# Rescheduling, over PE, ACT and DVE, of the side work on PSUM banks 6 and 7 within the sixteen-step blocks of the attention loop

A Trainium2 kernel in raw Bass, reviewed for correctness before it was run.

## The reference

~~~python
import numpy as np
import jax
import jax.numpy as jnp
def _softmax(x, axis=-1):
    return jax.nn.softmax(x, axis=axis)
def _gelu(x):
    return jax.nn.gelu(x, approximate=True)
def _silu(x):
    return jax.nn.silu(x)
def _sigmoid(x):
    return jax.nn.sigmoid(x)
def _layernorm(x, axis=-1, eps=1e-05):
    m = jnp.mean(x, axis=axis, keepdims=True)
    v = jnp.var(x, axis=axis, keepdims=True)
    return (x - m) / jnp.sqrt(v + eps)
def _scatter_add(tgt, idx, src, axis=0):
    return tgt.at[idx].add(src)
def _segment_sum(src, seg, n):
    return jax.ops.segment_sum(src, seg, n)
kernel_name = 'mk_seq_preln_d1_jaxref_r8_15c86d'
def setup_inputs(seed: int=0):
    np.random.seed(seed)
    _w = jnp.asarray
    def _L0_attn_setup():
        import jax, jax.numpy as jnp
        import numpy as np
        DIM = 128
        DIM_INNER = 192
        BATCH = 4
        SEQ = 512
        def log_g(x):
            return jnp.where(x >= 0, jnp.log(jax.nn.relu(x) + 0.5), -jax.nn.softplus(-x))
        def associative_scan_log(log_coeffs, log_values):
            a_star = jnp.cumsum(log_coeffs, axis=1)
            log_h0_plus_b = jax.lax.cumlogsumexp(log_values - a_star, axis=1)
            return a_star + log_h0_plus_b
        def _reference_tuple_inner(x, W_hg, b_hg, W_out, b_out, h0):
            seq_len = x.shape[1]
            hg = jnp.einsum('bsd,ed->bse', x, W_hg) + b_hg
            hidden, gate = jnp.split(hg, 2, axis=-1)
            log_coeffs = -jax.nn.softplus(gate)
            log_z = -jax.nn.softplus(-gate)
            log_values = log_z + log_g(hidden)
            prev_log_hidden = jnp.broadcast_to(log_g(h0)[None, None, :], (x.shape[0], 1, h0.shape[0]))
            log_values = jnp.concatenate([prev_log_hidden, log_values], axis=1)
            log_coeffs = jnp.pad(log_coeffs, ((0, 0), (1, 0), (0, 0)))
            log_out = associative_scan_log(log_coeffs, log_values)
            out = jnp.exp(log_out[:, -seq_len:])
            next_hidden = out[:, -1:]
            next_log_hidden = log_out[:, -1:]
            y = jnp.einsum('bsd,ed->bse', out, W_out) + b_out
            return (y, next_hidden, next_log_hidden)
        key = jax.random.key(seed)
        ks = jax.random.split(key, 6)
        s_in = 1.0 / np.sqrt(DIM)
        s_out = 1.0 / np.sqrt(DIM_INNER)
        return {'x': jax.random.normal(ks[0], (BATCH, SEQ, DIM), jnp.float32), 'W_hg': jax.random.normal(ks[1], (2 * DIM_INNER, DIM), jnp.float32) * s_in, 'b_hg': jnp.zeros((2 * DIM_INNER,), jnp.float32), 'W_out': jax.random.normal(ks[2], (DIM, DIM_INNER), jnp.float32) * s_out, 'b_out': jnp.zeros((DIM,), jnp.float32), 'h0': jax.random.normal(ks[3], (DIM_INNER,), jnp.float32)}
    _L0_attn_in = _L0_attn_setup()
    def _L0_ffn_setup():
        import jax, jax.numpy as jnp
        import numpy as np
        B, S, D, H, E, F, K = (2, 128, 128, 16, 8, 512, 2)
        EPS = 1e-05
        def _layernorm(x, g, b):
            mu = jnp.mean(x, axis=-1, keepdims=True)
            var = jnp.mean(jnp.square(x - mu), axis=-1, keepdims=True)
            return (x - mu) * jax.lax.rsqrt(var + EPS) * g + b
        key = jax.random.key(seed)
        ks = jax.random.split(key, 12)
        w = lambda k, shape: jax.random.normal(k, shape, dtype=jnp.float32) * 0.02
        return {'x': jax.random.normal(ks[0], (B, S, D), dtype=jnp.float32), 'ln1_g': jnp.ones((D,), jnp.float32), 'ln1_b': jnp.zeros((D,), jnp.float32), 'ln2_g': jnp.ones((D,), jnp.float32), 'ln2_b': jnp.zeros((D,), jnp.float32), 'Wq': w(ks[1], (D, D)), 'Wk': w(ks[2], (D, D)), 'Wv': w(ks[3], (D, D)), 'Wo': w(ks[4], (D, D)), 'Wg': w(ks[5], (D, E)), 'W1': w(ks[6], (E, D, F)), 'b1': jnp.zeros((E, F), jnp.float32), 'W2': w(ks[7], (E, F, D)), 'b2': jnp.zeros((E, D), jnp.float32)}
    _L0_ffn_in = _L0_ffn_setup()
    _d = {'L0_attn_x': _L0_attn_in['x'], 'L0_attn_W_hg': _L0_attn_in['W_hg'], 'L0_attn_b_hg': _L0_attn_in['b_hg'], 'L0_attn_W_out': _L0_attn_in['W_out'], 'L0_attn_b_out': _L0_attn_in['b_out'], 'L0_attn_h0': _L0_attn_in['h0'], 'L0_ffn_ln1_g': _L0_ffn_in['ln1_g'], 'L0_ffn_ln1_b': _L0_ffn_in['ln1_b'], 'L0_ffn_ln2_g': _L0_ffn_in['ln2_g'], 'L0_ffn_ln2_b': _L0_ffn_in['ln2_b'], 'L0_ffn_Wq': _L0_ffn_in['Wq'], 'L0_ffn_Wk': _L0_ffn_in['Wk'], 'L0_ffn_Wv': _L0_ffn_in['Wv'], 'L0_ffn_Wo': _L0_ffn_in['Wo'], 'L0_ffn_Wg': _L0_ffn_in['Wg'], 'L0_ffn_W1': _L0_ffn_in['W1'], 'L0_ffn_b1': _L0_ffn_in['b1'], 'L0_ffn_W2': _L0_ffn_in['W2'], 'L0_ffn_b2': _L0_ffn_in['b2']}
    _x0 = _d['L0_attn_x']
    _d['L0_attn_x'] = jax.random.normal(jax.random.fold_in(jax.random.key(seed), 1), (32, 256, 128), dtype=_x0.dtype)
    del _x0
    return _d
def reference(L0_attn_x, L0_attn_W_hg, L0_attn_b_hg, L0_attn_W_out, L0_attn_b_out, L0_attn_h0, L0_ffn_ln1_g, L0_ffn_ln1_b, L0_ffn_ln2_g, L0_ffn_ln2_b, L0_ffn_Wq, L0_ffn_Wk, L0_ffn_Wv, L0_ffn_Wo, L0_ffn_Wg, L0_ffn_W1, L0_ffn_b1, L0_ffn_W2, L0_ffn_b2):
    def _L0_attn_ref(x, W_hg, b_hg, W_out, b_out, h0):
        import jax, jax.numpy as jnp
        import numpy as np
        DIM = 128
        DIM_INNER = 192
        BATCH = 4
        SEQ = 512
        def log_g(x):
            return jnp.where(x >= 0, jnp.log(jax.nn.relu(x) + 0.5), -jax.nn.softplus(-x))
        def associative_scan_log(log_coeffs, log_values):
            a_star = jnp.cumsum(log_coeffs, axis=1)
            log_h0_plus_b = jax.lax.cumlogsumexp(log_values - a_star, axis=1)
            return a_star + log_h0_plus_b
        def _reference_tuple_inner(x, W_hg, b_hg, W_out, b_out, h0):
            seq_len = x.shape[1]
            hg = jnp.einsum('bsd,ed->bse', x, W_hg) + b_hg
            hidden, gate = jnp.split(hg, 2, axis=-1)
            log_coeffs = -jax.nn.softplus(gate)
            log_z = -jax.nn.softplus(-gate)
            log_values = log_z + log_g(hidden)
            prev_log_hidden = jnp.broadcast_to(log_g(h0)[None, None, :], (x.shape[0], 1, h0.shape[0]))
            log_values = jnp.concatenate([prev_log_hidden, log_values], axis=1)
            log_coeffs = jnp.pad(log_coeffs, ((0, 0), (1, 0), (0, 0)))
            log_out = associative_scan_log(log_coeffs, log_values)
            out = jnp.exp(log_out[:, -seq_len:])
            next_hidden = out[:, -1:]
            next_log_hidden = log_out[:, -1:]
            y = jnp.einsum('bsd,ed->bse', out, W_out) + b_out
            return (y, next_hidden, next_log_hidden)
        return _reference_tuple_inner(x, W_hg, b_hg, W_out, b_out, h0)[0]
    def _L0_ffn_ref(x, ln1_g, ln1_b, ln2_g, ln2_b, Wq, Wk, Wv, Wo, Wg, W1, b1, W2, b2):
        import jax, jax.numpy as jnp
        import numpy as np
        B, S, D, H, E, F, K = (2, 128, 128, 16, 8, 512, 2)
        EPS = 1e-05
        def _layernorm(x, g, b):
            mu = jnp.mean(x, axis=-1, keepdims=True)
            var = jnp.mean(jnp.square(x - mu), axis=-1, keepdims=True)
            return (x - mu) * jax.lax.rsqrt(var + EPS) * g + b
        Bb, Ss, Dd = x.shape
        Dh = Dd // H
        h = _layernorm(x, ln1_g, ln1_b)
        q = (h @ Wq).reshape(Bb, Ss, H, Dh)
        k = (h @ Wk).reshape(Bb, Ss, H, Dh)
        v = (h @ Wv).reshape(Bb, Ss, H, Dh)
        scores = jnp.einsum('bqhd,bkhd->bhqk', q, k) / jnp.sqrt(jnp.float32(Dh))
        attn = jax.nn.softmax(scores, axis=-1)
        ctx = jnp.einsum('bhqk,bkhd->bqhd', attn, v).reshape(Bb, Ss, Dd)
        x = x + ctx @ Wo
        m = _layernorm(x, ln2_g, ln2_b)
        xt = m.reshape(-1, Dd)
        T = xt.shape[0]
        probs = jax.nn.softmax(xt @ Wg, axis=-1)
        wts, idx = jax.lax.top_k(probs, K)
        wts = wts / jnp.sum(wts, axis=-1, keepdims=True)
        h1 = jax.nn.gelu(jnp.einsum('td,edf->etf', xt, W1) + b1[:, None, :])
        ye = jnp.einsum('etf,efd->etd', h1, W2) + b2[:, None, :]
        sel = ye[idx, jnp.arange(T)[:, None], :]
        moe_out = jnp.sum(wts[..., None] * sel, axis=1).reshape(Bb, Ss, Dd)
        return x + moe_out
    x = L0_attn_x
    x = x + _L0_attn_ref(_layernorm(x, axis=-1), L0_attn_W_hg, L0_attn_b_hg, L0_attn_W_out, L0_attn_b_out, L0_attn_h0)
    x = x + _L0_ffn_ref(_layernorm(x, axis=-1), L0_ffn_ln1_g, L0_ffn_ln1_b, L0_ffn_ln2_g, L0_ffn_ln2_b, L0_ffn_Wq, L0_ffn_Wk, L0_ffn_Wv, L0_ffn_Wo, L0_ffn_Wg, L0_ffn_W1, L0_ffn_b1, L0_ffn_W2, L0_ffn_b2)
    return x
_drawn_inputs = setup_inputs
def setup_inputs(seed=0):
    import zlib
    import numpy as np
    out = dict(_drawn_inputs(seed))
    spreads = {'L0_attn_b_hg': (0.0, 0.1),
     'L0_attn_b_out': (0.0, 0.1),
     'L0_ffn_ln1_g': (1.0, 0.6),
     'L0_ffn_ln1_b': (0.0, 0.8),
     'L0_ffn_ln2_g': (1.0, 0.6),
     'L0_ffn_ln2_b': (0.0, 0.8),
     'L0_ffn_b1': (0.0, 0.8),
     'L0_ffn_b2': (0.0, 0.28)}
    factors = {'L0_attn_h0': 3.165,
     'L0_ffn_Wq': 8.0,
     'L0_ffn_Wk': 8.0,
     'L0_ffn_Wv': 3.4,
     'L0_ffn_Wo': 3.972,
     'L0_ffn_W1': 3.478,
     'L0_ffn_W2': 3.185}
    for name, (base, spread) in spreads.items():
        noise = np.random.default_rng([zlib.crc32(name.encode()), seed]).standard_normal(out[name].shape)
        drawn = base * np.exp(spread * noise) if base else spread * noise
        out[name] = jnp.asarray(drawn.astype(out[name].dtype))
    for name, factor in factors.items():
        out[name] = (out[name] * factor).astype(out[name].dtype)
    return out
~~~

## The kernel before

This version passed the check below.

Parts that the change does not touch are left out, as marked.

~~~python
from contextlib import ExitStack
import numpy as np
import concourse.bass as bass
from concourse import mybir
ALU = mybir.AluOpType
ACT = mybir.ActivationFunctionType
AX = mybir.AxisListType
F32 = mybir.dt.float32
F16 = mybir.dt.float16
I32 = mybir.dt.int32
U32 = mybir.dt.uint32
P = 128
D = 128
NB, SL = 32, 256
T = NB * SL
NT = T // P
NG = NT // 4
NO = NT // 8
DI = 192
HC = DI // 2
HK = 64
NCH = DI // HK
H, DH = 16, 8
NE, F = 8, 512
FC = F // P
BS = 256
SEQ0 = [0, 12, 24, NB]
NP = len(SEQ0) - 1
# ... lines 29 to 33 left out
NBLK = BLK0[-1]
HN = TILE0[1]
TAB0 = [0, 2 * SEQ0[1] * SL // BS - (NE - 1)] + BLK0[2:]
NTAB = max(t1 - t0 for t0, t1 in zip(TAB0, TAB0[1:]))
NCLEAR = -(-NBLK * BS // 512)
EPS = 1e-5
MUL = 32.0
BIG = 3.0e38
C_ID = 0
C_TRI = C_ID + P
C_KEY = C_TRI + P
C_END = C_KEY + NE
# ... lines 46 to 54 left out
def layer_kernel(nc, x, w_hg, b_hg, w_out, b_out, h0, g1, be1, g2, be2, wq, wk, wv, wo, wg, w1, b1,
# ... lines 56 to 58 left out
    xs = nc.dram_tensor("expert_in", (NBLK * BS, 2 * D), F16, kind="Internal").ap()
    ys = nc.dram_tensor("expert_out", (NBLK * BS, D), F32, kind="Internal").ap()
    hl_dram = nc.dram_tensor("qk_parts", (NB, P, 4, SL), F16, kind="Internal").ap()
    ctx = ExitStack()
    with ctx:
        def sb(name, shape, dt=F32):
            return ctx.enter_context(nc.sbuf_tensor(name, shape, dt))
        def sem(name):
            return ctx.enter_context(nc.semaphore(name))
        bank = [ctx.enter_context(nc.psum_tensor(f"bank{k}", [P, 512], F32)) for k in range(8)]
# ... lines 69 to 72 left out
        X = sb("X", [P, NT, D])
        HT = sb("HT", [P, T])
        HTS = HT[:, :].bitcast(F16).rearrange("p (c t) -> p c t", c=2)
        MH = HT[:, :].rearrange("p (n d) -> p n d", d=D)
        V32 = MH
        MHL = HT[:, :].bitcast(F16).rearrange("p (n d) -> p n d", d=2 * D)
        Z = sb("Z", [P, NT, D])
# ... lines 80 to 101 left out
        QK = [sb(f"QK{s}", [P, 4, 2, SL], F16) for s in range(4)]
        VA = [sb(f"VA{s}", [P, 16, 64]) for s in range(2)]
# ... lines 104 to 131 left out
        PT = [view(512) for _ in range(8)]
        CT = view(512).rearrange("p (a t) -> p a t", a=2)
# ... lines 134 to 136 left out
        CN = view(2 * D).rearrange("p (t d) -> p t d", t=2)
        CNT = view(SL)
# ... lines 139 to 141 left out
        MT = view(512)
# ... lines 143 to 158 left out
        XT = [wst[q // 2][:, BS * (q % 2):BS * (q % 2) + BS].bitcast(F16).rearrange("p (c t) -> p c t", c=2)
# ... lines 160 to 162 left out
        GH, GL = ([QK[s][:, 2 * k:2 * k + 2, :, :].rearrange("p a b t -> p (a b t)") for s in range(4)]
                  for k in range(2))
        YB = [view(2 * D).rearrange("p (h d) -> p h d", h=2) for _ in range(2)]
# ... lines 166 to 238 left out
        wo_done = sem("wo_done")
        x3_ready = sem("x3_ready")
        wst_in = [sem(f"wst_in{k}") for k in range(2)]
        wsplit = sem("wsplit")
# ... lines 243 to 249 left out
        rs_last = sem("rs_last")
        lg_read = sem("lg_read")
        cnt_read = sem("cnt_read")
        xh5a = sem("xh5a")
        xh5d = sem("xh5d")
        tp5 = sem("tp5")
        mt_ready = sem("mt_ready")
        mh_ready = sem("mh_ready")
        base_ready = sem("base_ready")
        lg_done = sem("lg_done")
        tot_ready = sem("tot_ready")
        cnt_sum = sem("cnt_sum")
# ... lines 262 to 265 left out
        route_done = sem("route_done")
        scattered = [sem(f"scattered{k}") for k in range(NP)]
        xt_in = [sem(f"xt_in{k}") for k in range(4)]
        x7_ready = sem("x7_ready")
        hi5_ready = sem("hi5_ready")
        b1_done = sem("b1_done")
        b1_added = sem("b1_added")
        w1_own = sem("w1_own")
        id_ready = sem("id_ready")
# ... lines 275 to 287 left out
        NPAR = 24
        ROUTE = [q + 4 for q in SEQ0[1:]]
        ROUTE0 = ROUTE[0]
        LAST = NO - 1
        def stats_at(b):
            return (b - 5) // 4 if b >= 5 and (b - 5) % 4 == 0 and (b - 5) // 4 < LAST else None
        def group_at(b):
            j, g = divmod(b, 4)
            return 2 * j + g if b >= 0 and g < 2 and j < LAST else None
        LEAD = 26
# ... lines 298 to 303 left out
        def used(eng, sem_, n):
            if not isinstance(n, int) or n >= 1:
                eng.wait_ge(sem_, n)
        def part_of(tile):
# ... lines 308 to 324 left out
        def exists(b):
            return not isinstance(b, int) or 0 <= b < NBLK
        block = ctx.enter_context(nc.Block())
        @block.sync
# ... lines 329 to 437 left out
        def _(pool):
# ... lines 439 to 571 left out
            def moments5(j):
                T_, S_ = nc.gpsimd.tensor_tensor, nc.gpsimd.tensor_scalar
# ... lines 574 to 662 left out
            pool.wait_ge(base_ready, NO)
            for p in range(NP):
                pool.wait_ge(scattered[p], 32 * (TILE0[p + 1] - TILE0[p]))
            for part in range(NP):
                for s in range(2):
                    pool.wait_ge(yb_out[s], 16 * ((BLK0[part + 1] + 1 - s) // 2))
# ... lines 669 to 675 left out
        def _(act):
# ... lines 677 to 706 left out
            def gates(u):
                s, c, k = u % 3, u % NCH, u % 2
                H_, G_ = bank[2 * k][:, :], bank[2 * k + 1][:, :]
# ... lines 710 to 723 left out
                    last = nc.scalar.activation(Z[:, 4 * i + t, :], X[:, 4 * i + t, :], ACT.Identity,
                                                bias=nmr[j % 2][:, 0, k:k + 1], scale=rr[j % 2][:, 0, k:k + 1])
                last.then_inc(z_act, 1)
            def hi3(i):
                act.wait_ge(tp3, i + 1)
                if i >= 2:
                    act.wait_ge(qkv_done, i - 1)
                copy(htg[i % 2][:, 0, :], bank[6 + i % 2][:, :]).then_inc(ht_hi, 1)
            def parts3(i):
                s = i % 2
                act.wait_ge(qkv_done, i + 1)
                if i >= 2:
                    act.wait_ge(hl_out[s], 16 * (i // 2))
                for c in range(2):
                    last = nc.scalar.activation(hl[s][:, :, 2 * c, :],
                                                bank[3 * s + c][:, :].rearrange("p (b t) -> p b t", b=2),
                                                ACT.Identity, bias=bqkv[:, c:c + 1])
                last.then_inc(hi_ready, 1)
                copy(V32[:, 4 * i:4 * i + 4, :], bank[3 * s + 2][:, :].rearrange("p (n d) -> p n d", d=D))\
                    .then_inc(v3_ready, 1)
            act.wait_ge(scan_done, 2 * NCH * NO)
            for i in range(NG + 1):
                if i < NG:
                    zed(i)
                    hi3(i)
                if i >= 1:
                    parts3(i - 1)
            def exp_step(t):
                act.wait_ge(st_done, t + 1)
                if t >= 8:
                    act.wait_ge(pv_done, t // 4 - 1)
                nc.scalar.activation(PT[t % 8], bank[3 + t % 2][:, :], ACT.Exp, scale=DH ** -0.5)\
                    .then_inc(exp_done, 1)
            def max_evac(n):
                act.wait_ge(nmt_done, n + 1)
                if n >= 2:
                    act.wait_ge(nmt_in[(n - 2) % 4], 16 * ((n - 2) // 4 + 1))
                nc.scalar.activation(nmt[n % 2], bank[7][0:H, 0:SL], ACT.Copy, scale=1.0 / MUL)\
                    .then_inc(nmt_ready, 1)
            def ctx_evac(b):
                act.wait_ge(pv_done, 4 * b + 4)
                if b:
                    act.wait_ge(ctt_done, b)
                copy(CT, bank[5][:, :].rearrange("p (a t) -> p a t", a=2)).then_inc(ct_ready, 1)
            def cnt_evac(b):
                act.wait_ge(cnt_done, b + 1)
                nc.scalar.activation(CNT, bank[6][:, 0:SL], ACT.Identity, bias=bqkv[:, 2:3]).then_inc(cnt_ready, 1)
            def mt_evac(k):
                act.wait_ge(tp5, k + 1)
                if k:
                    act.wait_ge(lg_done, k)
                nc.scalar.activation(MT, bank[6][:, :], ACT.Identity, bias=aff[:, 3:4], scale=aff[:, 2:3])\
                    .then_inc(mt_ready, 1)
            def exp_gate(part):
                act.wait_ge(dif_ready, part + 1)
                n = TILE0[part + 1] - TILE0[part]
                nc.scalar.activation(w_2[:, 0:n], dif[:, 0:n], ACT.Exp).then_inc(exp6, 1)
            for s in range(2):
                act.wait_ge(hl_out[s], 16 * NG // 2)
            max_evac(0)
            for b in range(NB + 1):
                for c in range(16):
                    if b < NB:
                        exp_step(16 * b + c)
                    if c == 0 and group_at(b - 7) is not None:
                        mt_evac(group_at(b - 7))
                    for part in range(NP - 1):
                        if c == 2 and b == ROUTE[part] + 2:
                            exp_gate(part)
                    if b > 0 and c == 3:
                        ctx_evac(b - 1)
                    if b + 1 < NB and c == 9:
                        max_evac(b + 1)
                    if b > 0 and c == 10:
                        cnt_evac(b - 1)
            act.wait_ge(tab_ready, 1)
            def gelu(b, q):
                s = q % 2
                e = act.value_load(blke[0:1, bass.ds(b, 1)], min_val=0, max_val=NE - 1)
                act.wait_ge(up_done, b + 1)
                used(act, gl_ready, b - 1)
                for c in range(FC):
                    last = nc.scalar.activation(G32[s][:, BS * c:BS * c + BS],
                                                bank[2 + 2 * s + c // 2][:, BS * (c % 2):BS * (c % 2) + BS],
                                                ACT.Gelu_apprx_tanh, bias=b1s[:, bass.ds(e * FC + c, 1)])
                last.then_inc(gelu_done, 1)
                used(act, down_done, b - 3)
                act.wait_ge(gelu_done, b + 1)
                copy(GH[q][:, 0:2 * BS], G32[s][:, 0:2 * BS]).then_inc(gh_act, 1)
            def experts(b, q):
                if exists(b + 2):
                    gelu(b + 2, (q + 2) % 4)
            def normed_last():
                act.wait_ge(nmr5, 1)
                act.wait_ge(tp5, 2 * LAST - 2)
                act.wait_ge(mh_ready, LAST - 1)
                for t in range(4):
                    last = nc.scalar.activation(xh[LAST % 2][:, t, :], Z[:, 8 * LAST + t, :], ACT.Identity,
                                                bias=nmr[1][:, 0, t:t + 1], scale=rr[1][:, 0, t:t + 1])
                last.then_inc(xh5a, 1)
            def mt_last():
                for g in range(2):
                    act.wait_ge(tp5, 2 * LAST + g + 1)
                    nc.scalar.activation(MT_last[g], bank[g][:, :], ACT.Identity, bias=aff[:, 3:4],
                                         scale=aff[:, 2:3]).then_inc(mt_ready, 1)
            def hi_last():
                act.wait_ge(xh5a, 1)
                act.wait_ge(xh5d, 1)
                copy(octet(MHL, LAST)[:, :, 0:D], xh[LAST % 2][:, :, :]).then_inc(hi5_ready, 1)
            experts(-2, 2)
            experts(-1, 3)
            normed_last()
            experts(0, 0)
            mt_last()
            experts(1, 1)
            hi_last()
            blocks(act, 2, experts, next_part=lambda p: act.wait_ge(tab_ready, p + 1))
            exp_gate(NP - 1)
        @block.vector
        def _(dve):
            V = nc.vector
            count = [0]
            def own(ins):
                ins.then_inc(dve_own, 1)
                count[0] += 1
            def settled():
                dve.wait_ge(dve_own, count[0])
            def stats(j, buf):
                for t in range(8):
# ... lines 853 to 977 left out
            def max_chunk(u):
# ... lines 979 to 982 left out
                V.tensor_reduce(nmax[n % 2][:, :, 4 * j + g],
                                bank[u % 3][:, :].rearrange("p (q t) -> p q t", q=2),
                                AX.X, ALU.max, negate=True).then_inc(max_done, 1)
            def b1_add(k):
                dve.wait_ge(b1_done, k + 1)
                dve.wait_ge(more_in, 48)
                V.tensor_tensor(b1s[:, FC * k:FC * k + FC], b1s[:, FC * k:FC * k + FC],
                                bank[7][:, 256 + FC * k:256 + FC * k + FC], ALU.add).then_inc(b1_added, 1)
            def ctx_norm(b):
                dve.wait_ge(ctt_done, b + 1)
# ... lines 993 to 999 left out
            def ctx_add(b):
                dve.wait_ge(wo_done, b + 1)
                z2 = Z[:, 2 * b:2 * b + 2, :]
                V.tensor_tensor(z2, bank[7][:, 0:2 * D].rearrange("p (n d) -> p n d", d=D), z2, ALU.add)\
                    .then_inc(x3_ready, 1)
            def stat5(j, t):
                if t == 0:
                    dve.wait_ge(x3_ready, 4 * j + 4)
                    if j:
                        dve.wait_ge(norm5, j)
                last = V.bn_stats(mom[:, t, :], Z[:, 8 * j + t, :])
                if t == 7:
                    last.then_inc(st5, 1)
            def read_logits(k):
                dve.wait_ge(lg_done, k + 1)
                part = part_of(4 * k)
                g = k - GRP0[part]
                V.tensor_copy(lgs[part][:, 4 * NE * g:4 * NE * g + 4 * NE], bank[7][:, 288:288 + 4 * NE])\
                    .then_inc(lg_read, 1)
            def step(ins):
                own(ins)
# ... lines 1021 to 1025 left out
            def route(part):
# ... lines 1027 to 1032 left out
                of_blocks = slice(TAB0[part], TAB0[part + 1])
                sums = bank[1][:, 0:2 * NE] if part == NP - 1 else bank[7][:, 320:320 + 2 * NE]
                def over_e(v):
                    return v[:, :, None].broadcast_to([P, nt, NE])
                keys = cst[:, None, C_KEY:C_KEY + NE].broadcast_to([P, nt, NE])
                if part < NP - 1:
                    dve.wait_ge(lg_read, GRP0[part + 1])
                dve.wait_ge(ones_ready, 1)
                dve.wait_ge(more_in, 48)
                for src, oh, m, r in ((lg, oh1_, m1, r1), (l2_, oh2_, m2, r2)):
# ... lines 1043 to 1051 left out
                    yield
                    if src is lg:
                        step(V.scalar_tensor_tensor(l2_, oh1_, -BIG, lg, ALU.mult, ALU.add))
                        yield
# ... lines 1056 to 1065 left out
                dve.wait_ge(cnt_sum, part + 1)
                V.tensor_copy(cnts, sums).then_inc(cnt_read, 1)
                dve.wait_ge(cnt_read, part + 1)
                yield
                number, before = cnts[:, 0:NE], cnts[:, NE:2 * NE]
# ... lines 1071 to 1092 left out
                yield
                start = (0.0, endb[:, 2 * NE - 1:2 * NE], float(BLK0[NP - 1]))[part]
                step(V.tensor_tensor_scan(ends, ones[:, 0:ns], nblk[:, 0:ns], start, ALU.mult, ALU.add))
                yield
# ... lines 1097 to 1106 left out
                yield
                if part < NP - 1:
                    if part == 0:
                        step(V.tensor_scalar(rows, ends, float(BS), None, ALU.mult))
                        yield
                    limit = rows[:, NE * part:NE * part + NE]
                    after = begs[:, NE:] if part == 0 else begs[:, 0:NE]
                    step(V.scalar_tensor_tensor(shift, after, float(BS), limit, ALU.mult, ALU.subtract))
                    yield
                    step(V.tensor_tensor(by_expert(prd), by_expert(dst), limit[:, :, None].broadcast_to([P, NE, nt]),
                                         ALU.is_ge))
                    yield
                    step(V.tensor_tensor(by_expert(prd), by_expert(prd), shift[:, :, None].broadcast_to([P, NE, nt]),
                                         ALU.mult))
                    yield
                    step(V.tensor_tensor(dst, dst, prd, ALU.add))
                    yield
                if part == 0:
                    step(V.scalar_tensor_tensor(room, full, float(BS), number, ALU.mult, ALU.subtract))
                    yield
                    step(V.tensor_tensor(free, rows[:, NE:], room, ALU.subtract))
                    yield
                for q, (oh, df) in enumerate(((oh1_, d1f), (oh2_, d2f))):
                    step(V.tensor_tensor(by_tile(prd), by_tile(oh), by_expert(dst).rearrange("p e n -> p n e"), ALU.mult))
                    yield
                    step(V.tensor_reduce(df, by_tile(prd), AX.X, ALU.add))
                    yield
                    last = V.tensor_copy(idx[:, q, of_tiles], df)
                    if q == 0:
                        yield
                last.then_inc(idx_ready, 1)
                yield
                ends = (endb[0:1, 0:NE], endb[0:1, :], endl[0:1, :])[part]
                ne = 3 * NE if part == 1 else NE
                past = blkc[:, 0:nb * ne].rearrange("p (b e) -> p b e", e=ne)
                step(V.tensor_tensor(past, blkn[:, of_blocks, None].broadcast_to([1, nb, ne]),
                                     ends[:, None, :].broadcast_to([1, nb, ne]), ALU.is_ge))
                yield
                step(V.tensor_reduce(blkf[:, 0:nb], past, AX.X, ALU.add))
                yield
                if part == 1:
                    step(V.tensor_copy(blki[:, 0:nb], blkf[:, 0:nb]))
                    yield
                    V.tensor_scalar(blke[:, of_blocks], blki[:, 0:nb], NE - 1, None, ALU.bitwise_and)\
                        .then_inc(tab_ready, 1)
                else:
                    V.tensor_scalar(blke[:, of_blocks], blkf[:, 0:nb], float(NE - 1), None, ALU.min)\
                        .then_inc(tab_ready, 1)
                yield
                dve.wait_ge(exp6, part + 1)
                step(V.tensor_scalar(w_1, w_2, 1.0, None, ALU.add))
                yield
                step(V.reciprocal(wts[:, 0, of_tiles], w_1))
                yield
                V.tensor_tensor(wts[:, 1, of_tiles], w_2, wts[:, 0, of_tiles], ALU.mult).then_inc(route_done, 1)
                for done in (idx_ready, tab_ready, route_done):
                    dve.wait_ge(done, part + 1)
                yield
            routes = [route(part) for part in range(NP - 1)]
            for u in range(LEAD):
                max_chunk(u)
            for b in range(NB + 1):
                for c in range(16):
                    if 16 * b + c + LEAD < 16 * NB:
                        max_chunk(16 * b + c + LEAD)
                    if stats_at(b) is not None and c < 8:
                        stat5(stats_at(b), c)
                    if c == 5 and 2 <= b < 2 + NE:
                        if group_at(b - 7) is not None:
                            dve.wait_ge(lg_done, group_at(b - 7) + 1)
                        b1_add(b - 2)
                    if c == 6 and group_at(b - 7) is not None:
                        read_logits(group_at(b - 7))
                    for r0, rest in zip(ROUTE, routes):
                        if 16 * r0 + 6 <= 16 * b + c < 16 * r0 + 22 or 16 * r0 + 37 <= 16 * b + c < 16 * r0 + 78:
                            next(rest, None)
                            if 16 * b + c + LEAD >= 16 * NB:
                                next(rest, None)
                    if b == NB and c < 6:
                        if c == 0:
                            dve.wait_ge(x3_ready, NB - 1)
                            dve.wait_ge(norm5, LAST)
                        V.bn_stats(mom[:, c, :], Z[:, 8 * LAST + c, :])
                    if b > 0 and c == 6:
                        ctx_norm(b - 1)
                    if b > 0 and c == 13:
                        ctx_add(b - 1)
            for rest in routes:
                for _ in rest:
                    pass
            def split(b, q):
                dve.wait_ge(gelu_done, b + 1)
                used(dve, down_done, b - 3)
                V.tensor_copy(GH[q][:, 2 * BS:], G32[q % 2][:, 2 * BS:]).then_inc(gh_own, 1)
                dve.wait_ge(gh_act, b + 1)
                dve.wait_ge(gh_own, b + 1)
                V.tensor_tensor(GL[q], G32[q % 2], GH[q], ALU.subtract).then_inc(gl_ready, 1)
            def expert_of(b):
                return dve.value_load(blke[0:1, bass.ds(b, 1)], min_val=0, max_val=NE - 1)
            def y_out(b, s, e=None):
                if e is None:
                    e = expert_of(b)
                dve.wait_ge(down_done, b + 1)
                used(dve, yb_out[s], 8 * (b - s))
                parts = bank[6 + s][:, :].rearrange("p (h k d) -> p h k d", h=2, k=2)
                bias = b2b[:, bass.ds(e, 1), :].broadcast_to([P, 2, D])
                V.tensor_tensor(YB[s], parts[:, :, 1, :], bias, ALU.add).then_inc(y_own, 1)
                dve.wait_ge(y_own, b + 1)
                V.tensor_tensor(YB[s], parts[:, :, 0, :], YB[s], ALU.add).then_inc(yb_ready, 1)
            def experts(b, q):
                if exists(b - 1):
                    y_out(b - 1, (q + 1) % 2)
                if exists(b + 2):
                    split(b + 2, (q + 2) % 4)
            def offsets_last():
                s = LAST % 2
                dve.wait_ge(rs_last, 1)
                V.scalar_tensor_tensor(nmr[s][:, 0, :], mean[s][:, :], -1.0, rr[s][:, 0, :], ALU.mult, ALU.mult)\
                    .then_inc(nmr5, 1)
                dve.wait_ge(tp5, 2 * LAST - 2)
                dve.wait_ge(mh_ready, LAST - 1)
                for t in range(4, 8):
                    last = V.tensor_scalar(xh[s][:, t, :], Z[:, 8 * LAST + t, :], mean[s][:, t:t + 1],
                                           rr[s][:, 0, t:t + 1], ALU.subtract, ALU.mult)
                last.then_inc(xh5d, 1)
            def logits_last():
                dve.wait_ge(lg_done, 2 * NO)
                step(V.tensor_copy(lgs[NP - 1][:, -8 * NE:], bank[0][:, 0:8 * NE]))
                dve.wait_ge(lg_read, 2 * LAST)
            dve.wait_ge(x3_ready, NB)
            for t in range(6, 8):
                last = V.bn_stats(mom[:, t, :], Z[:, 8 * LAST + t, :])
            own(last)
            settled()
            moments(LAST, norm_last)
            rest = route(NP - 1)
            e = None
            for b in range(-2, 16):
                if b >= 1:
                    y_out(b - 1, (b - 1) % 2, e)
                if b >= 0:
                    e = expert_of(b)
                split(b + 2, (b + 2) % 4)
                if b == -2:
                    offsets_last()
                if b == 1:
                    logits_last()
                for _ in range({1: 2, 5: 5, 6: 0}.get(b, 3) if 1 <= b < 13 else 0):
                    next(rest)
            y_out(15, 1, e)
# ... lines 1257 to 1284 left out
        def _(pe):
# ... lines 1286 to 1416 left out
            def pv(G):
# ... lines 1418 to 1431 left out
                last.then_inc(pv_done, 1)
            def max_t(n):
                pe.wait_ge(max_done, 16 * n + 16)
                if n > 0:
                    pe.wait_ge(nmt_ready, n)
                    pe.wait_ge(x3_ready, max(n - 2, 0))
                for qt in range(2):
                    last = mm(bank[7][0:H, P * qt:P * qt + P], nmax[n % 2][:, qt, :], ident)
                last.then_inc(nmt_done, 1)
            def b1_shift(k, half):
                if half == 0:
                    pe.wait_ge(wst_in[k % 2], 16 * (k // 2 + 1))
                    pe.wait_ge(x3_ready, k + 1)
                for c in range(FC // 2 * half, FC // 2 * half + FC // 2):
                    last = mm(bank[7][:, 256 + FC * k + c:256 + FC * k + c + 1], wst[k % 2][:, P * c:P * c + P],
                              aff[:, 3:4])
                if half == 1:
                    last.then_inc(b1_done, 1)
            def ctx_t(b):
                pe.wait_ge(ct_ready, b + 1)
                if b:
# ... lines 1453 to 1457 left out
                last.then_inc(ctt_done, 1)
            def ctx_n(b):
                pe.wait_ge(cn_ready, b + 1)
                for qt in range(2):
                    last = nc.tensor.transpose(bank[6][:, P * qt:P * qt + P], CN[:, qt, :], ident)
                last.then_inc(cnt_done, 1)
            def ctx_o(b, more):
                pe.wait_ge(cnt_ready, b + 1)
                if more:
# ... lines 1467 to 1469 left out
                last.then_inc(wo_done, 1)
            def tp5_group(k):
                j, g = divmod(k, 2)
                pe.wait_ge(xh5, k + 1)
                transposes(bank[6], xh[j % 2], 4 * g).then_inc(tp5, 1)
            def logits(k, dst, mt, tiles=range(4)):
                if tiles[0] == 0:
                    pe.wait_ge(mt_ready, k + 1)
                for t in tiles:
                    last = mm(dst[:, NE * t:NE * t + NE], mt[:, P * t:P * t + P], wgs[:, :])
                if tiles[-1] == 3:
                    last.then_inc(lg_done, 1)
            def counts(part, dst):
                pe.wait_ge(tot_ready, part + 1)
                mm(dst[:, 0:NE], ones[:, 0:P], tot)
# ... lines 1485 to 1487 left out
            for u in range(LEAD):
                scores(0, u, False, True)
                if u == 17:
                    max_t(0)
            pe.wait_ge(lo_ready, NG)
            pe.wait_ge(v3_ready, NG)
            def expert_of(b):
                return pe.value_load(blke[0:1, bass.ds(b, 1)], min_val=0, max_val=NE - 1)
            def up_part(w, e, c):
                return w[:, bass.ds(e, 1), P * c:P * c + P].rearrange("p a f -> p (a f)")
            def up(b, q, e):
                for c in range(FC):
                    dst = bank[2 + 2 * (q % 2) + c // 2][:, BS * (c % 2):BS * (c % 2) + BS]
                    mm(dst, up_part(w1h, e, c), XT[q][:, 0, :], stop=False)
                    yield
                    mm(dst, up_part(w1h, e, c), XT[q][:, 1, :], start=False, stop=False)
                    yield
                    last = mm(dst, up_part(w1l, e, c), XT[q][:, 0, :], start=False)
                    if c < FC - 1:
                        yield
                last.then_inc(up_done, 1)
                yield
            def down(b, q, e):
                for h in range(2):
                    dst = bank[6 + q % 2][:, 2 * P * h:2 * P * h + 2 * P]
                    for c in range(FC):
                        x = slice(BS * c + P * h, BS * c + P * h + P)
                        w = w2p[:, bass.ds(e, 1), c, :, :].rearrange("p a k d -> p (a k d)")
                        mm(dst, GH[q][:, x], w, start=c == 0, stop=False)
                        yield
                        w = w2p[:, bass.ds(e, 1), c, 0, :].rearrange("p a d -> p (a d)")
                        last = mm(dst[:, 0:P], GL[q][:, x], w, start=False, stop=c == FC - 1)
                        if h == 0 or c < FC - 1:
                            yield
                last.then_inc(down_done, 1)
                yield
            known = {}
            def experts(b):
                q, u, qu = b % 4, b + 3, (b + 3) % 4
                for x in (u, b):
                    if exists(x) and x not in known:
                        known[x] = expert_of(x)
                ups, downs = [], []
                if exists(u):
                    pe.wait_ge(xt_in[qu], 4 * (u - qu) + 16)
                    used(pe, gelu_done, u - 1)
                    ups = up(u, qu, known[u])
                if exists(b):
                    pe.wait_ge(gl_ready, b + 1)
                    used(pe, yb_ready, b - 1)
                    downs = down(b, q, known.pop(b))
                for turn in range(12):
                    for _ in zip(range(1), ups):
                        pass
                    for _ in zip(range(1 + turn % 2), downs):
                        pass
                    if turn == 4 and exists(b + 4):
                        if b + 4 in TAB0:
                            pe.wait_ge(tab_ready, TAB0.index(b + 4) + 1)
                        known[b + 4] = expert_of(b + 4)
            for t in range(16 * NB + 16):
                b, c = t // 16, t % 16
                if b < NB:
                    scores(t, t + LEAD, True, t + LEAD < 16 * NB)
                if 16 * NB - LEAD <= t < 16 * NB:
                    warm(t)
                if c % 4 == 2 and 6 <= t < 16 * NB + 6:
                    pv((t - 6) // 4)
                if c < 2 and 2 <= b < 2 + NE:
                    b1_shift(b - 2, c)
                if c in (3, 4) and group_at(b - 7) is not None:
                    pe.wait_ge(x3_ready, b - 1)
                    pe.wait_ge(lg_read, group_at(b - 7))
                    logits(group_at(b - 7), bank[7][:, 288:288 + 4 * NE], MT, range(2 * c - 6, 2 * c - 4))
                for part in range(NP - 1):
                    if c == 3 and b == ROUTE[part] + 2:
                        pe.wait_ge(x3_ready, b - 1)
                        counts(part, bank[7][:, 320:320 + 2 * NE])
                if b > 0 and c == 5:
                    if group_at(b - 7) is not None:
                        pe.wait_ge(mt_ready, group_at(b - 7) + 1)
                    ctx_t(b - 1)
                if b + 1 < NB and c == 8:
                    if 2 <= b < 2 + NE:
                        pe.wait_ge(b1_added, b - 1)
                    if group_at(b - 7) is not None:
                        pe.wait_ge(lg_read, group_at(b - 7) + 1)
                    if b - 2 in ROUTE:
                        pe.wait_ge(cnt_read, ROUTE.index(b - 2) + 1)
                    max_t(b + 1)
                if b > 0 and c == 9:
                    ctx_n(b - 1)
                if b > 0 and c == 12:
                    ctx_o(b - 1, b + 1 < NB)
                if c == 13 and group_at(b - 6) is not None:
                    tp5_group(group_at(b - 6))
                if b == NB and c == 6:
                    pe.wait_ge(tab_ready, 1)
                    pe.wait_ge(max_done, 16 * NB)
                    pe.wait_ge(wsplit, 4 * NE)
                    experts(-3)
                if b == NB and c == 10:
                    experts(-2)
            pe.wait_ge(x3_ready, NB)
            experts(-1)
            experts(0)
            pe.wait_ge(xh5a, 1)
            transposes(bank[0], xh[LAST % 2], 0).then_inc(tp5, 1)
            pe.wait_ge(xh5d, 1)
            transposes(bank[1], xh[LAST % 2], 4).then_inc(tp5, 1)
            experts(1)
            pe.wait_ge(mt_ready, 2 * NO)
            for g in range(2):
                logits(2 * LAST + g, bank[0][:, 4 * NE * g:4 * NE * g + 4 * NE], MT_last[g])
            for b in range(2, NBLK):
                if b == 7:
                    counts(NP - 1, bank[1][:, 0:2 * NE])
                experts(b)
def kernel(**inputs):
    import concourse.bacc as bacc
    from concourse.bass_utils import run_bass_kernel_spmd
    a = {k: np.asarray(v) for k, v in inputs.items()}
    const, const_sel, const_blk = constants()
    arrays = {
        "x": a["L0_attn_x"],
        "w_hg": a["L0_attn_W_hg"].T,
        "b_hg": a["L0_attn_b_hg"].reshape(4, HC).T,
        "w_out": a["L0_attn_W_out"].T,
        "b_out": a["L0_attn_b_out"].reshape(1, D),
        "h0": a["L0_attn_h0"].reshape(2, HC).T,
        "g1": a["L0_ffn_ln1_g"].reshape(D, 1),
        "be1": a["L0_ffn_ln1_b"].reshape(D, 1),
        "g2": a["L0_ffn_ln2_g"].reshape(D, 1),
        "be2": a["L0_ffn_ln2_b"].reshape(D, 1),
        "wq": a["L0_ffn_Wq"],
        "wk": a["L0_ffn_Wk"],
        "wv": a["L0_ffn_Wv"],
        "wo": a["L0_ffn_Wo"],
        "wg": a["L0_ffn_Wg"],
        "w1": a["L0_ffn_W1"],
        "b1": a["L0_ffn_b1"].reshape(NE, FC, P).transpose(2, 0, 1).reshape(P, NE * FC),
        "w2": a["L0_ffn_W2"],
        "b2": a["L0_ffn_b2"],
        "const": const,
        "const_sel": const_sel,
        "const_blk": const_blk,
    }
    arrays = {k: np.ascontiguousarray(v) for k, v in arrays.items()}
    nc = bacc.Bacc("TRN2", target_bir_lowering=False, num_devices=1)
    args = [nc.dram_tensor(k, v.shape, mybir.dt.from_np(v.dtype), kind="ExternalInput").ap()
            for k, v in arrays.items()]
    args.append(nc.dram_tensor("out", (NB, SL, D), F32, kind="ExternalOutput").ap())
    layer_kernel(nc, *args)
    return run_bass_kernel_spmd(nc, [arrays], core_ids=[0]).results[0]["out"]
~~~

## The change

The change gathers the small PE jobs that run between the score matmuls (bias shift, group transposes, logits, counts, context transposes, max transposes, output projection) into four slots per block, at c = 0, 4, 8 and 12. The bank 7 reads on DVE for logits, bias and context output are grouped at c = 13, so PE needs one `x3_ready` wait at the start of a block instead of several waits spread through it. The transposes of a token group move into the block that consumes them, `mt_evac` follows at c = 2, and the logits are split between c = 4 and c = 12. The results are meant to stay the same, with fewer interruptions of the PE stream.

~~~diff
--- before.py
+++ after.py
@@ -784,9 +784,9 @@
             for b in range(NB + 1):
                 for c in range(16):
                     if b < NB:
                         exp_step(16 * b + c)
-                    if c == 0 and group_at(b - 7) is not None:
+                    if c == 2 and group_at(b - 7) is not None:
                         mt_evac(group_at(b - 7))
                     for part in range(NP - 1):
                         if c == 2 and b == ROUTE[part] + 2:
                             exp_gate(part)
@@ -1170,14 +1170,8 @@
                     if 16 * b + c + LEAD < 16 * NB:
                         max_chunk(16 * b + c + LEAD)
                     if stats_at(b) is not None and c < 8:
                         stat5(stats_at(b), c)
-                    if c == 5 and 2 <= b < 2 + NE:
-                        if group_at(b - 7) is not None:
-                            dve.wait_ge(lg_done, group_at(b - 7) + 1)
-                        b1_add(b - 2)
-                    if c == 6 and group_at(b - 7) is not None:
-                        read_logits(group_at(b - 7))
                     for r0, rest in zip(ROUTE, routes):
                         if 16 * r0 + 6 <= 16 * b + c < 16 * r0 + 22 or 16 * r0 + 37 <= 16 * b + c < 16 * r0 + 78:
                             next(rest, None)
                             if 16 * b + c + LEAD >= 16 * NB:
@@ -1186,10 +1180,14 @@
                         if c == 0:
                             dve.wait_ge(x3_ready, NB - 1)
                             dve.wait_ge(norm5, LAST)
                         V.bn_stats(mom[:, c, :], Z[:, 8 * LAST + c, :])
-                    if b > 0 and c == 6:
+                    if b > 0 and c == 5:
                         ctx_norm(b - 1)
+                    if c == 13 and group_at(b - 7) is not None:
+                        read_logits(group_at(b - 7))
+                    if c == 13 and 2 <= b < 2 + NE:
+                        b1_add(b - 2)
                     if b > 0 and c == 13:
                         ctx_add(b - 1)
             for rest in routes:
                 for _ in rest:
@@ -1552,37 +1550,40 @@
                 if 16 * NB - LEAD <= t < 16 * NB:
                     warm(t)
                 if c % 4 == 2 and 6 <= t < 16 * NB + 6:
                     pv((t - 6) // 4)
-                if c < 2 and 2 <= b < 2 + NE:
-                    b1_shift(b - 2, c)
-                if c in (3, 4) and group_at(b - 7) is not None:
-                    pe.wait_ge(x3_ready, b - 1)
-                    pe.wait_ge(lg_read, group_at(b - 7))
-                    logits(group_at(b - 7), bank[7][:, 288:288 + 4 * NE], MT, range(2 * c - 6, 2 * c - 4))
-                for part in range(NP - 1):
-                    if c == 3 and b == ROUTE[part] + 2:
+                if c == 0:
+                    if 0 < b <= NB:
                         pe.wait_ge(x3_ready, b - 1)
-                        counts(part, bank[7][:, 320:320 + 2 * NE])
-                if b > 0 and c == 5:
+                    if 3 <= b < 3 + NE:
+                        pe.wait_ge(b1_added, b - 2)
+                    if 2 <= b < 2 + NE:
+                        b1_shift(b - 2, 0)
+                        b1_shift(b - 2, 1)
                     if group_at(b - 7) is not None:
-                        pe.wait_ge(mt_ready, group_at(b - 7) + 1)
-                    ctx_t(b - 1)
-                if b + 1 < NB and c == 8:
-                    if 2 <= b < 2 + NE:
-                        pe.wait_ge(b1_added, b - 1)
+                        tp5_group(group_at(b - 7))
+                if c == 4:
+                    for part in range(NP - 1):
+                        if b == ROUTE[part] + 2:
+                            counts(part, bank[7][:, 320:320 + 2 * NE])
                     if group_at(b - 7) is not None:
-                        pe.wait_ge(lg_read, group_at(b - 7) + 1)
-                    if b - 2 in ROUTE:
-                        pe.wait_ge(cnt_read, ROUTE.index(b - 2) + 1)
-                    max_t(b + 1)
-                if b > 0 and c == 9:
-                    ctx_n(b - 1)
-                if b > 0 and c == 12:
-                    ctx_o(b - 1, b + 1 < NB)
-                if c == 13 and group_at(b - 6) is not None:
-                    tp5_group(group_at(b - 6))
-                if b == NB and c == 6:
+                        pe.wait_ge(lg_read, group_at(b - 7))
+                        logits(group_at(b - 7), bank[7][:, 288:288 + 4 * NE], MT, range(2))
+                    if b > 0:
+                        ctx_t(b - 1)
+                if c == 8:
+                    if b + 1 < NB:
+                        if b - 2 in ROUTE:
+                            pe.wait_ge(cnt_read, ROUTE.index(b - 2) + 1)
+                        max_t(b + 1)
+                    if b > 0:
+                        ctx_n(b - 1)
+                if c == 12:
+                    if b > 0:
+                        ctx_o(b - 1, b + 1 < NB)
+                    if group_at(b - 7) is not None:
+                        logits(group_at(b - 7), bank[7][:, 288:288 + 4 * NE], MT, range(2, 4))
+                if b == NB and c == 5:
                     pe.wait_ge(tab_ready, 1)
                     pe.wait_ge(max_done, 16 * NB)
                     pe.wait_ge(wsplit, 4 * NE)
                     experts(-3)
~~~

## The check

The check is the build for the chip, then a run in the instruction-level simulator with its race detector on. The run must end, and the outputs must be finite and agree with the reference within bounds. The ways it can end:

A. it passes
B. a data race: two accesses to the same memory (SBUF, PSUM or DRAM) that nothing orders, a PSUM bank conflict among them
C. a semaphore race: a wait that different increments can meet, or an increment or clear that is not ordered with a wait and can change what the wait sees
D. deadlock or hang: instructions wait on each other for ever, whether the build finds the cycle, the simulator stops, or the run times out
E. NaN or inf turns up in an output or on the way
F. wrong values: finite, but they differ from the reference by more than the check allows
G. a read of memory that was never written or still holds another tile's data, or an access out of bounds
H. the build refuses the kernel: no space, an operand or instruction that the hardware rules do not allow, or a check of the builder such as low-precision accumulation
I. the chip stops the program with an error

## The review, before the run

**Group schedule.** `group_at(b - 7)` gives group 0 at b = 7, 1 at 8, 2 at 11, 3 at 12, 4 at 15, 5 at 16, and so on to 10 at 27, 11 at 28, 12 at 31 and 13 at 32. All 14 groups still get one `tp5_group`, one `mt_evac`, two half `logits` and one `read_logits`. The final counts of `tp5`, `mt_ready`, `lg_done` and `lg_read` are unchanged.

**Bank 6.**
- `tp5_group` at c = 0 follows `ctx_o(b - 2)`, whose `cnt_ready` wait closes ACT's read in `cnt_evac`.
- `mt_evac` at c = 2 waits for `tp5`.
- `ctx_t` at c = 4 no longer has its own `mt_ready` wait, but the half `logits` just before it does (`if tiles[0] == 0`).
- `ctx_n` still waits for `cn_ready`. Safe.

**MT.** There is one buffer. `mt_evac(k)` waits for `lg_done >= k`, which the second half of the previous group raises. Safe.

**Bank 7.** The Trainium skill's page "PSUM — Partial Sum Buffer" says that two engines must not touch one bank and quadrant together, even on different columns. This makes the move of `b1_add` to c = 13 worth checking, because the only PE semaphore it waits for is `b1_done`, raised at PE c = 0.
- In the same DVE step, `max_chunk(16 * b + c + LEAD)` runs first. It needs the scores that PE issues at step c = 13, after `ctx_o` and `max_t`, so those writes are finished.
- In blocks with a group, `read_logits` also waits for `lg_done`, raised after `ctx_o`.
- PE's next bank 7 write comes after `pe.wait_ge(x3_ready, b - 1)`. `ctx_add(b - 2)` follows the other two reads in DVE order, so this one wait covers all three.
- `b1_added >= b - 2` for b = 3 to 10 matches the increments.
- `counts` still has the `cnt_read` wait before `max_t`. Safe.

**Context chain.** `pv` at c = 2, `ctx_evac` at 3, `ctx_t` at 4, `ctx_norm` at 5, `ctx_n` at 8, `cnt_evac` at 10, `ctx_o` at 12, `ctx_add` at 13. No cycle.

**Tail.** `experts(-3)` at c = 5 comes after `pv(127)` at c = 2 and `ctx_t(31)` at c = 4. Banks 2 and 3 are free.

**Route generators on DVE.** This is the place that deserves the least trust. The condition `16 * r0 + 6 <= 16 * b + c` is unchanged. With `ROUTE = [16, 28, 36]`, part 0 starts at step 262, which is b = 16, c = 6. Its opening code, as shown, contains `dve.wait_ge(lg_read, GRP0[part + 1])` ahead of the first visible yield.

Part 0 holds 12 sequences, which is 24 tiles or 6 groups, so the wait is for 6. `lg_read` rises only in `read_logits`, by one per group. Group 5, the sixth, belongs to b = 16.

Before the change, `read_logits(5)` ran at b = 16, c = 6, placed just above the route loop in the same step. The +6 offset fitted exactly.

After the change it runs at c = 13, which is step 269. At step 262 DVE has read groups 0 to 4, so `lg_read` is 5. DVE then blocks on a value that only its own instruction seven steps later can supply, and it executes in order.

PE does not escape either. It runs out of free score banks a few steps later, because `max_chunk` has stopped, and never reaches the second half of `logits(5)` at c = 12. Part 1 repeats the pattern: step 454 waits for 12, while group 11 is read at step 461.

The left-out lines cannot easily rescue this. GRP0 must be [0, 6, 12, 16] for the indexing `g = k - GRP0[part]` to fit the parts, and the six lines at the start of `route` look like local slices.

Values, shapes and dtypes are otherwise untouched, and no earlier race was found.

Chances: A 2%, B 3%, C 1%, D 92%, E 0.5%, F 0.5%, G 0.5%, H 0.3%, I 0.2%.

Forecast: D

## The result

The version deadlocked.

~~~text
DeadlockException: Deadlock detected!
simulate(): machine quiescent with 42 timeline(s) still parked — deadlock:
  core 0 I-1270: parked on SemWait { wait: SyncWait { sync_type: semaphore, id: 177, ant_name: Some("pv_done"), wait_mode: sem_ge_imm, wait_value: Some(68), wait_reg: None }, receive_overhead_ns: 35 }
  core 0 I-1271: parked on DeviceAcquire { device: Engine { engine: Pool, component: WAIT_STAGE }, role: OTHER, parts: DeviceParts { mask: 65535, mode: 0 } }
  core 0 I-1273: parked on DeviceAcquire { device: Engine { engine: Pool, component: WAIT_STAGE }, role: OTHER, parts: DeviceParts { mask: 65535, mode: 0 } }
  core 0 I-13310: parked on DeviceAcquire { device: Engine { engine: PE, component: WAIT_STAGE }, role: OTHER, parts: DeviceParts { mask: 65535, mode: 0 } }
  core 0 I-13310: parked on SemWait { wait: SyncWait { sync_type: semaphore, id: 168, ant_name: Some("max_done"), wait_mode: sem_ge_imm, wait_value: Some(290), wait_reg: None }, receive_overhead_ns: 29 }
  core 0 I-13311: parked on DeviceAcquire { device: Engine { engine: PE, component: WAIT_STAGE }, role: OTHER, parts: DeviceParts { mask: 65535, mode: 0 } }
  core 0 I-13312: parked on DeviceAcquire { device: Engine { engine: PE, component: WAIT_STAGE }, role: OTHER, parts: DeviceParts { mask: 65535, mode: 0 } }
  core 0 I-13313: parked on DeviceAcquire { device: Engine { engine: PE, component: WAIT_STAGE }, role: OTHER, parts: DeviceParts { mask: 65535, mode: 0 } }
  core 0 I-13315: parked on DeviceAcquire { device: Engine { engine: PE, component: WAIT_STAGE }, role: OTHER, parts: DeviceParts { mask: 65535, mode: 0 } }
  core 0 I-13316: parked on DeviceAcquire { device: Engine { engine: PE, component: WAIT_STAGE }, role: OTHER, parts: DeviceParts { mask: 65535, mode: 0 } }
  core 0 I-13317: parked on DeviceAcquire { device: Engine { engine: PE, component: WAIT_STAGE }, role: OTHER, parts: DeviceParts { mask: 65535, mode: 0 } }
  core 0 I-13318: parked on DeviceAcquire { device: Engine { engine: PE, component: WAIT_STAGE }, role: OTHER, parts: DeviceParts { mask: 65535, mode: 0 } }
  core 0 I-13321: parked on DeviceAcquire { device: Engine { engine: PE, component: ISSUE_QUEUE }, role: OTHER, parts: DeviceParts { mask: 65535, mode: 0 } }
  core 0 I-359: parked on SemWait { wait: SyncWait { sync_type: semaphore, id: 175, ant_name: Some("st_done"), wait_mode: sem_ge_imm, wait_value: Some(272), wait_reg: None }, receive_overhead_ns: 0 }
  core 0 I-3659: parked on SemWait { wait: SyncWait { sync_type: semaphore, id: 1
~~~

## The repair

A later version passed the same check. Against the failing version:

~~~diff
--- before.py
+++ after.py
@@ -1166,19 +1166,19 @@
             for u in range(LEAD):
                 max_chunk(u)
             for b in range(NB + 1):
                 for c in range(16):
                     if 16 * b + c + LEAD < 16 * NB:
                         max_chunk(16 * b + c + LEAD)
                     if stats_at(b) is not None and c < 8:
                         stat5(stats_at(b), c)
                     for r0, rest in zip(ROUTE, routes):
-                        if 16 * r0 + 6 <= 16 * b + c < 16 * r0 + 22 or 16 * r0 + 37 <= 16 * b + c < 16 * r0 + 78:
+                        if 16 * r0 + 14 <= 16 * b + c < 16 * r0 + 30 or 16 * r0 + 38 <= 16 * b + c < 16 * r0 + 79:
                             next(rest, None)
                             if 16 * b + c + LEAD >= 16 * NB:
                                 next(rest, None)
                     if b == NB and c < 6:
                         if c == 0:
                             dve.wait_ge(x3_ready, NB - 1)
                             dve.wait_ge(norm5, LAST)
                         V.bn_stats(mom[:, c, :], Z[:, 8 * LAST + c, :])
                     if b > 0 and c == 5:
~~~

## Why

**Fault.** The change moved `read_logits` on DVE from c = 6 to c = 13. It left the route window at `16 * r0 + 6 <= 16 * b + c`.

Code order on DVE, with `ROUTE = [16, 28, 36]`:
- The waiter is the first `next(rest, None)` of route 0, at step 16·16 + 6 = 262 (b = 16, c = 6). It runs into `dve.wait_ge(lg_read, GRP0[part + 1])`.
- The holder is `read_logits(group_at(b - 7))`, the only shown raiser of `lg_read`. For b = 16, `group_at(9)` is 5, and that call now stands at c = 13, step 269.

Part 0 has 12 sequences, 24 tiles, 6 groups, so the wait is for 6. Groups 0 to 4 have been read by step 262, so `lg_read` is 5. DVE therefore waits for its own later instruction. Before the change, `read_logits(5)` stood just above the route loop in step 262.

**The message.** In step 262, `max_chunk(288)` runs before the route loop. It is the 289th chunk, so `max_done` stops at 289. The tool shows PE parked on `max_done` at 290.

That value is not one of `max_t` (`16 * n + 16`) nor of the tail (`16 * NB`), so it must come from a left-out line, most likely in `scores`. Score banks rotate by `u % 3`. If `scores` waits for the chunk three back, 290 belongs to u = 292, which PE issues at t = 266 (b = 16, c = 10). PE then never reaches c = 12, where the second half of `logits` raises `lg_done` for group 5.

The parked waits for `pv_done` 68 (4·17) and `st_done` 272 (16·17) both ask for the whole of block 16. They are followers of the stop, not causes.

**Repair.** The start of the first window, 6 to 14, cures the fault. Route 0 now begins at step 270, after `read_logits(5)` at 269. Route 1 begins at 462, after group 11 is read at 461, where the old window would have blocked at 454 for 12 groups. An offset of 13 would still block (not run), because the route loop stands above `read_logits` within a step. The wait itself is untouched and is now met by an earlier DVE instruction, so nothing is merely silenced.

Moving the end from 22 to 30 keeps sixteen steps in the first window. Cutting it to eight could leave the totals unfinished when PE's `counts` waits for `tot_ready` at offset 36. Whether that would block again depends on left-out lines (not run).

Moving the second window from 37–78 to 38–79 does not touch this fault. It keeps the route two steps behind `counts`, which the change moved from c = 3 to c = 4. No shown line requires it.

**Not settled.** The listing breaks off before any entry that names `lg_read`, and `GRP0`, `scores` and the first lines of `route` are left out. The value 290 still speaks for a stop inside step 262. A yield hidden ahead of the wait would have let `max_chunk(289)` run at step 263 and satisfied PE. No run separates the four changed bounds.

## On a chip

It would hang on a chip too: DVE waits for a semaphore that only its own later instruction can lead to raising, and the Trainium skill's page "TensorE: Matmul & The Clock Gate" describes the VectorE queue as strict FIFO. The skill's page "Debugging Trainium Hangs" lists unsatisfiable semaphore waits among the usual causes of a kernel hang. No chip run is shown.

## The review in hindsight

The review named the fault and its letter. The deciding step was to take a condition the diff leaves unchanged, `16 * r0 + 6 <= 16 * b + c`, and place it against the moved `read_logits`: step 262 against step 269, with `lg_read` at 5 and 6 wanted.

It also followed the stop to PE: "It runs out of free score banks a few steps later, because `max_chunk` has stopped, and never reaches the second half of `logits(5)` at c = 12." The parked wait for `max_done` 290 agrees with that, being one more than the 289 chunks DVE finishes by step 262.

Two points rested on left-out lines, the values of `GRP0` and the absence of a yield ahead of the wait. The review said so. The tool's number later supported the second. The claim that part 1 repeats the pattern was not exercised by the failing run, which stopped in block 16, though the repaired offset fits it.

## What to carry to other kernels

When work is moved to another slot of a hand-written schedule, list every wait that the work's semaphore feeds, including those in code the change leaves alone, and compare slot numbers. A wait on an in-order engine can never be met if its value cannot be reached without an increment that the same engine makes later in its own program. Generators stepped by a window condition need the same check: the offset of the window is a promise about what has already run, and within one step the textual order decides.
